# Expert block: the sig/weighed/glu pipeline and the ps_a banks go from two deep to four, with the semaphores re-counted

A Trainium2 kernel in raw Bass, reviewed for correctness before it was run.

## The reference

~~~python
import numpy as np
import jax
import jax.numpy as jnp
def _softmax(x, axis=-1):
    return jax.nn.softmax(x, axis=axis)
def _gelu(x):
    return jax.nn.gelu(x, approximate=True)
def _silu(x):
    return jax.nn.silu(x)
def _sigmoid(x):
    return jax.nn.sigmoid(x)
def _layernorm(x, axis=-1, eps=1e-05):
    m = jnp.mean(x, axis=axis, keepdims=True)
    v = jnp.var(x, axis=axis, keepdims=True)
    return (x - m) / jnp.sqrt(v + eps)
def _scatter_add(tgt, idx, src, axis=0):
    return tgt.at[idx].add(src)
def _segment_sum(src, seg, n):
    return jax.ops.segment_sum(src, seg, n)
kernel_name = 'mk_adaln_d1_jaxref_r8_8ff9f5'
def setup_inputs(seed: int=0):
    np.random.seed(seed)
    _w = jnp.asarray
    def _L0_attn_setup():
        import jax, jax.numpy as jnp
        import numpy as np
        EPS_RMS = 1e-06
        EPS_GN = 1e-05
        def rms_norm(x, w, eps=EPS_RMS):
            var = jnp.mean(x * x, axis=-1, keepdims=True)
            return w * (x * jax.lax.rsqrt(var + eps))
        key = jax.random.key(seed)
        B, T, D, H, LORA, F = (4, 256, 128, 16, 64, 512)
        dk = D // H
        ks = jax.random.split(key, 20)
        s = 0.02
        def n(k, shape, scale=s):
            return jax.random.normal(k, shape, dtype=jnp.float32) * scale
        return {'x': n(ks[0], (B, T, D), 1.0), 'ln1_w': jnp.ones((D,), jnp.float32), 'mu_r': jax.random.uniform(ks[1], (D,), jnp.float32), 'mu_k': jax.random.uniform(ks[2], (D,), jnp.float32), 'mu_v': jax.random.uniform(ks[3], (D,), jnp.float32), 'mu_w': jax.random.uniform(ks[4], (D,), jnp.float32), 'mu_g': jax.random.uniform(ks[5], (D,), jnp.float32), 'Wr': n(ks[6], (D, D)), 'Wk': n(ks[7], (D, D)), 'Wv': n(ks[8], (D, D)), 'Wg': n(ks[9], (D, D)), 'Wo': n(ks[10], (D, D)), 'w0': n(ks[11], (D,), 0.5), 'wA': n(ks[12], (D, LORA)), 'wB': n(ks[13], (LORA, D)), 'u': n(ks[14], (H, dk), 0.5), 'gn_w': jnp.ones((H, dk), jnp.float32), 'gn_b': jnp.zeros((H, dk), jnp.float32), 'ln2_w': jnp.ones((D,), jnp.float32), 'ffn_w1': n(ks[15], (D, F)), 'ffn_w2': n(ks[16], (F, D))}
    _L0_attn_in = _L0_attn_setup()
    def _L0_ffn_setup():
        import jax, jax.numpy as jnp
        import numpy as np
        TOP_K = 2
        EPS = 1e-09
        key = jax.random.key(seed)
        ks = jax.random.split(key, 6)
        B, T, D, H, E = (4, 256, 128, 256, 8)
        x = jax.random.normal(ks[0], (B, T, D), dtype=jnp.float32)
        Wg = jax.random.normal(ks[1], (E, D), dtype=jnp.float32) * 0.02
        W1 = jax.random.normal(ks[2], (E, 2 * H, D), dtype=jnp.float32) * 0.02
        b1 = jax.random.normal(ks[3], (E, 2 * H), dtype=jnp.float32) * 0.02
        Wo = jax.random.normal(ks[4], (D, H), dtype=jnp.float32) * 0.02
        bo = jax.random.normal(ks[5], (D,), dtype=jnp.float32) * 0.02
        return {'x': x, 'Wg': Wg, 'W1': W1, 'b1': b1, 'Wo': Wo, 'bo': bo}
    _L0_ffn_in = _L0_ffn_setup()
    _L0_c = _w((lambda *s: np.random.randn(*s).astype(np.float32) * 0.05)(8, 128))
    _L0_wmod = _w((lambda *s: np.random.randn(*s).astype(np.float32) * 0.05)(128, 6 * 128) * 128 ** (-0.5))
    _d = {'L0_attn_x': _L0_attn_in['x'], 'L0_attn_ln1_w': _L0_attn_in['ln1_w'], 'L0_attn_mu_r': _L0_attn_in['mu_r'], 'L0_attn_mu_k': _L0_attn_in['mu_k'], 'L0_attn_mu_v': _L0_attn_in['mu_v'], 'L0_attn_mu_w': _L0_attn_in['mu_w'], 'L0_attn_mu_g': _L0_attn_in['mu_g'], 'L0_attn_Wr': _L0_attn_in['Wr'], 'L0_attn_Wk': _L0_attn_in['Wk'], 'L0_attn_Wv': _L0_attn_in['Wv'], 'L0_attn_Wg': _L0_attn_in['Wg'], 'L0_attn_Wo': _L0_attn_in['Wo'], 'L0_attn_w0': _L0_attn_in['w0'], 'L0_attn_wA': _L0_attn_in['wA'], 'L0_attn_wB': _L0_attn_in['wB'], 'L0_attn_u': _L0_attn_in['u'], 'L0_attn_gn_w': _L0_attn_in['gn_w'], 'L0_attn_gn_b': _L0_attn_in['gn_b'], 'L0_attn_ln2_w': _L0_attn_in['ln2_w'], 'L0_attn_ffn_w1': _L0_attn_in['ffn_w1'], 'L0_attn_ffn_w2': _L0_attn_in['ffn_w2'], 'L0_ffn_Wg': _L0_ffn_in['Wg'], 'L0_ffn_W1': _L0_ffn_in['W1'], 'L0_ffn_b1': _L0_ffn_in['b1'], 'L0_ffn_Wo': _L0_ffn_in['Wo'], 'L0_ffn_bo': _L0_ffn_in['bo'], 'L0_c': _L0_c, 'L0_wmod': _L0_wmod}
    _x0 = _d['L0_attn_x']
    _d['L0_attn_x'] = jax.random.normal(jax.random.fold_in(jax.random.key(seed), 1), (8, 1024, 128), dtype=_x0.dtype)
    del _x0
    return _d
def reference(L0_attn_x, L0_attn_ln1_w, L0_attn_mu_r, L0_attn_mu_k, L0_attn_mu_v, L0_attn_mu_w, L0_attn_mu_g, L0_attn_Wr, L0_attn_Wk, L0_attn_Wv, L0_attn_Wg, L0_attn_Wo, L0_attn_w0, L0_attn_wA, L0_attn_wB, L0_attn_u, L0_attn_gn_w, L0_attn_gn_b, L0_attn_ln2_w, L0_attn_ffn_w1, L0_attn_ffn_w2, L0_ffn_Wg, L0_ffn_W1, L0_ffn_b1, L0_ffn_Wo, L0_ffn_bo, L0_c, L0_wmod):
    def _L0_attn_ref(x, ln1_w, mu_r, mu_k, mu_v, mu_w, mu_g, Wr, Wk, Wv, Wg, Wo, w0, wA, wB, u, gn_w, gn_b, ln2_w, ffn_w1, ffn_w2):
        import jax, jax.numpy as jnp
        import numpy as np
        EPS_RMS = 1e-06
        EPS_GN = 1e-05
        def rms_norm(x, w, eps=EPS_RMS):
            var = jnp.mean(x * x, axis=-1, keepdims=True)
            return w * (x * jax.lax.rsqrt(var + eps))
        B, T, D = x.shape
        H, dk = u.shape
        h = rms_norm(x, ln1_w)
        xx = jnp.pad(h[:, :-1], ((0, 0), (1, 0), (0, 0))) - h
        xr = h + xx * mu_r
        xk = h + xx * mu_k
        xv = h + xx * mu_v
        xw = h + xx * mu_w
        xg = h + xx * mu_g
        r = (xr @ Wr).reshape(B, T, H, dk)
        k = (xk @ Wk).reshape(B, T, H, dk)
        v = (xv @ Wv).reshape(B, T, H, dk)
        g = jax.nn.silu(xg @ Wg)
        w = w0 + jnp.tanh(xw @ wA) @ wB
        decay = jnp.exp(-jnp.exp(w)).reshape(B, T, H, dk)
        rT = jnp.moveaxis(r, 1, 0)
        kT = jnp.moveaxis(k, 1, 0)
        vT = jnp.moveaxis(v, 1, 0)
        dT = jnp.moveaxis(decay, 1, 0)
        def step(S, inps):
            rt, kt, vt, dt = inps
            kv = kt[..., :, None] * vt[..., None, :]
            o = jnp.einsum('bhk,bhkv->bhv', rt, S + u[None, :, :, None] * kv)
            S = dt[..., None] * S + kv
            return (S, o)
        S0 = jnp.zeros((B, H, dk, dk), x.dtype)
        _, oT = jax.lax.scan(step, S0, (rT, kT, vT, dT))
        o = jnp.moveaxis(oT, 0, 1)
        mean = jnp.mean(o, axis=-1, keepdims=True)
        var = jnp.var(o, axis=-1, keepdims=True)
        o = (o - mean) * jax.lax.rsqrt(var + EPS_GN) * gn_w + gn_b
        o = (o * g.reshape(B, T, H, dk)).reshape(B, T, D)
        x = x + o @ Wo
        h2 = rms_norm(x, ln2_w)
        x = x + jax.nn.gelu(h2 @ ffn_w1, approximate=False) @ ffn_w2
        return x
    def _L0_ffn_ref(x, Wg, W1, b1, Wo, bo):
        import jax, jax.numpy as jnp
        import numpy as np
        TOP_K = 2
        EPS = 1e-09
        E = Wg.shape[0]
        gate_logits = jnp.einsum('btd,ed->bte', x, Wg)
        gate_scores = jax.nn.softmax(gate_logits, axis=-1)
        topk_val, topk_idx = jax.lax.top_k(gate_scores, TOP_K)
        topk_val = topk_val / (topk_val.sum(axis=-1, keepdims=True) + EPS)
        comb = (jax.nn.one_hot(topk_idx, E, dtype=x.dtype) * topk_val[..., None]).sum(axis=-2)
        out = jnp.zeros_like(x)
        for e in range(E):
            h = jnp.einsum('btd,hd->bth', x, W1[e]) + b1[e]
            a, b = jnp.split(h, 2, axis=-1)
            g = a * jax.nn.sigmoid(b)
            eo = jnp.einsum('bth,dh->btd', g, Wo) + bo
            out = out + eo * comb[..., e:e + 1]
        return out
    x = L0_attn_x
    mod = (_silu(L0_c) @ L0_wmod).reshape(L0_c.shape[0], 6, 1, -1)
    sa, ca, ga, sb, cb, gb = (mod[:, 0], mod[:, 1], mod[:, 2], mod[:, 3], mod[:, 4], mod[:, 5])
    ga = (2 * (ga >= 0) - 1) * jnp.maximum(jnp.abs(ga), 0.25)
    gb = (2 * (gb >= 0) - 1) * jnp.maximum(jnp.abs(gb), 0.25)
    h = _layernorm(x, axis=-1) * (1 + ca) + sa
    x = x + ga * _L0_attn_ref(h, L0_attn_ln1_w, L0_attn_mu_r, L0_attn_mu_k, L0_attn_mu_v, L0_attn_mu_w, L0_attn_mu_g, L0_attn_Wr, L0_attn_Wk, L0_attn_Wv, L0_attn_Wg, L0_attn_Wo, L0_attn_w0, L0_attn_wA, L0_attn_wB, L0_attn_u, L0_attn_gn_w, L0_attn_gn_b, L0_attn_ln2_w, L0_attn_ffn_w1, L0_attn_ffn_w2)
    h = _layernorm(x, axis=-1) * (1 + cb) + sb
    x = x + gb * _L0_ffn_ref(h, L0_ffn_Wg, L0_ffn_W1, L0_ffn_b1, L0_ffn_Wo, L0_ffn_bo)
    return x
_drawn_inputs = setup_inputs
def setup_inputs(seed=0):
    import zlib
    import numpy as np
    out = dict(_drawn_inputs(seed))
    spreads = {'L0_attn_ln1_w': (1.0, 0.6),
     'L0_attn_gn_w': (1.0, 0.6),
     'L0_attn_gn_b': (0.0, 0.8),
     'L0_attn_ln2_w': (1.0, 0.6)}
    factors = {'L0_attn_mu_r': 8.0,
     'L0_attn_mu_k': 8.0,
     'L0_attn_mu_v': 8.0,
     'L0_attn_mu_w': 8.0,
     'L0_attn_mu_g': 8.0,
     'L0_attn_Wr': 8.0,
     'L0_attn_Wk': 8.0,
     'L0_attn_Wv': 8.0,
     'L0_attn_Wg': 8.0,
     'L0_attn_Wo': 8.0,
     'L0_attn_w0': 8.0,
     'L0_attn_wA': 8.0,
     'L0_attn_wB': 8.0,
     'L0_attn_u': 8.0,
     'L0_attn_ffn_w1': 4.154,
     'L0_attn_ffn_w2': 4.09,
     'L0_ffn_Wg': 8.0,
     'L0_ffn_W1': 8.0,
     'L0_ffn_b1': 64.0,
     'L0_ffn_Wo': 8.0,
     'L0_ffn_bo': 64.0}
    for name, (base, spread) in spreads.items():
        noise = np.random.default_rng([zlib.crc32(name.encode()), seed]).standard_normal(out[name].shape)
        drawn = base * np.exp(spread * noise) if base else spread * noise
        out[name] = jnp.asarray(drawn.astype(out[name].dtype))
    for name, factor in factors.items():
        out[name] = (out[name] * factor).astype(out[name].dtype)
    return out
~~~

## The kernel before

This version passed the check below.

Parts that the change does not touch are left out, as marked.

~~~python
from contextlib import ExitStack
import numpy as np
import concourse.bass as bass
from concourse import mybir
F32 = mybir.dt.float32
F32R = mybir.dt.float32r
ALU = mybir.AluOpType
ACT = mybir.ActivationFunctionType
AX_X = mybir.AxisListType.X
P = 128
EPS_LN = 1e-5
EPS_RMS = 1e-6
EPS_GN = 1e-5
EPS_TOPK = 1e-9
GATE_MIN = 0.25
class Signals:
    def __init__(self, nc, block, names, lists):
        self.by_name = {n: nc.alloc_semaphore(f"{block}_{n}") for n in names}
        for n, k in lists.items():
            self.by_name[n] = [nc.alloc_semaphore(f"{block}_{n}{i}") for i in range(k)]
    def __getitem__(self, name):
        return self.by_name[name]
# ... lines 23 to 33 left out
def build(nc, ins, out):
    x_in = ins["L0_attn_x"]
    B, T, D = x_in.shape
    H, DK = ins["L0_attn_u"].shape
    LORA = ins["L0_attn_wA"].shape[1]
    FF = ins["L0_attn_ffn_w1"].shape[1]
    E, H2, _ = ins["L0_ffn_W1"].shape
    HE = H2 // 2
    NT = 512
    NQ = NT // P
    TPB = T // NT
    TILES = B * TPB
    NF = FF // P
# ... lines 47 to 50 left out
    mods_dram = nc.dram_tensor("mods_scratch", (B, 6, D), F32, kind="Internal").ap()
    x2_dram = nc.dram_tensor("x2_scratch", (TILES, P, NQ, D), F32, kind="Internal").ap()
    h3_dram = nc.dram_tensor("h3_scratch", (TILES, P, NT), F32, kind="Internal").ap()
    comb_dram = nc.dram_tensor("comb_scratch", (TILES, NQ * E, P), F32, kind="Internal").ap()
    with ExitStack() as keep:
        csum_all = keep.enter_context(nc.sbuf_tensor("csum_all", [P, TILES * NQ], F32))
        ident = keep.enter_context(nc.sbuf_tensor("ident", [P, P], F32))
# ... lines 58 to 62 left out
def attention_block(nc, ins, x_rows, mods_dram, x2_dram, h3_dram, comb_dram, csum_all, ident,
                    B, D, H, DK, LORA, NF, E, NT, NQ, TPB, TILES):
    LAST = TILES - 1
    ORDER = [0, 2, 4, 6, 1, 3, 5, 7]
    STAGES = 6
    (ROW_LN1, ROW_MUR, ROW_MUK, ROW_MUV, ROW_MUW, ROW_MUG, ROW_W0, ROW_U, ROW_LN2, ROW_GNW, ROW_GNB) = range(11)
    NROWS = 11
    SA, A1, GA, SB, A2, GB = range(6)
    with ExitStack() as ctx:
        def sb(name, shape, dt=F32):
            return ctx.enter_context(nc.sbuf_tensor(name, shape, dt))
        def bank(name):
            return ctx.enter_context(nc.psum_tensor(name, [P, 512], F32))
# ... lines 76 to 229 left out
        def _(pool):
# ... lines 231 to 246 left out
            pool.wait_ge(s["mods_in"], 16)
            def rstd(src, tmp, dst, scale, eps, ready_in, tile, mid, done):
                after(pool, ready_in, tile)
                apart(pool, s["pool_passed"])
                pool.tensor_scalar(tmp[:], src, scale, eps, ALU.mult, ALU.add).then_inc(mid, 1)
                after(pool, mid, tile)
                pool.tensor_tensor(dst[:], tmp[:], minus_half[:], ALU.pow).then_inc(done, 1)
            def step(it, now, u, pair):
                f1, f2, m, k1, k2, k3 = stage_tiles(now)
                on = active(it)
                def products(idx):
# ... lines 258 to 269 left out
                    else:
                        after(pool, s["rs_ready"][idx], m - 1)
                        pool.tensor_tensor(dst[:, 0:1], rT[p][:, 0:1], state_end[:, j:j + 1], ALU.mult) \
                            .then_inc(s["rs_ready"][idx], 1)
                if on[4]:
# ... lines 275 to 289 left out
                if on[0]:
# ... lines 291 to 295 left out
                    apart(pool, s["pool_passed"])
                    pool.tensor_tensor(h_all[:, f1], h_all[:, f1], mod_row(SA, bt), ALU.add).then_inc(s["h_ready"], 1)
                if on[2]:
                    products(4)
                if on[5]:
# ... lines 301 to 306 left out
                    apart(pool, s["pool_passed"])
                    pool.tensor_tensor(h3[:], h3[:], mod_row(SB, bt), ALU.add).then_inc(s["h3_ready"], 1)
                if on[2]:
                    products(5)
# ... lines 311 to 316 left out
                if on[4]:
# ... lines 318 to 324 left out
                    after(pool, s["xre_loaded"][p], batch_of(pair, u, 4), 16, 16)
                    pool.tensor_tensor(x2[p][:], x2[p][:], xre[p][:], ALU.add).then_inc(s["x2_ready"], 1)
            run_pipeline(pool, step)
        @block.scalar
        def _(act):
# ... lines 330 to 343 left out
            act.wait_ge(s["setup_step"], 2)
            def sum_squares(src, room, dst, done):
                for q in range(NQ):
                    ins_ = act.activation(room[:, q, :], src[:, q, :], ACT.Square, accum_out=dst[:, q:q + 1])
                ins_.then_inc(done, 1)
            def scale_rows(dst, src, scale, done):
                for q in range(NQ):
                    ins_ = act.activation(dst[:, q, :], src[:, q, :], ACT.Copy, scale=scale[:, q:q + 1])
                ins_.then_inc(done, 1)
            def step(it, now, u, pair):
                f1, f2, m, k1, k2, k3 = stage_tiles(now)
                on = active(it)
                def gelu(c):
                    after(act, s["ffn1_ps"][c], k2)
                    after(act, s["ffn2_ps"], k2 - 1)
                    act.activation(gel[c][:], (ps_k2 if c % 2 == 0 else ps_g)[:], ACT.Gelu).then_inc(s["gelu_ready"][c], 1)
                if on[4]:
                    after(act, s["x1_ready"], k2)
# ... lines 362 to 385 left out
                if on[3]:
                    after(act, s["var_ready"], k1)
                    after(act, s["rsg_ready"], k1 - 1)
                    act.activation(sd_g[:], var_g[:], ACT.Sqrt, scale=1.0 / DK, bias=eps_gn[:]).then_inc(s["sd_ready"], 1)
                if on[4]:
                    after(act, s["h2T_ps"], k2)
# ... lines 392 to 409 left out
                if on[3]:
                    after(act, s["onT_ps"], k1)
                    after(act, s["ogated_ready"], k1 - 1)
                    act.activation(o_aff[:], ps_k1[:], ACT.Identity, scale=cols[:, ROW_GNW:ROW_GNW + 1],
                                   bias=cols[:, ROW_GNB:ROW_GNB + 1]).then_inc(s["oaff_ready"], 1)
                if on[4]:
                    gelu(2)
# ... lines 417 to 428 left out
                if on[1]:
                    p = 1 - u
                    after(act, s["w_ps"], f2)
                    act.activation(expw[:], ps_f[0][:], ACT.Exp, bias=cols[:, ROW_W0:ROW_W0 + 1]).then_inc(s["expw_ready"], 1)
                    after(act, s["expw_ready"], f2)
                    after(act, s["scan_ready"][DK - 1], f2 - 2)
# ... lines 435 to 459 left out
        def _(pe):
# ... lines 461 to 464 left out
            for i in range(2):
                pe.matmul(ps_f[i][0:B, 0:3 * P], c_cols[:], staged[:, 3 * i:3 * i + 3, :].rearrange("p a d -> p (a d)"),
                          start=True, stop=True).then_inc(s["mod_ps"], 1)
            pe.wait_ge(s["vectors_in"], 16 * NROWS)
            pe.transpose(ps_k2[:, 0:ROW_GNW], rows[:], ident[0:ROW_GNW, 0:ROW_GNW])
# ... lines 470 to 477 left out
            def step(it, now, u, pair):
                f1, f2, m, k1, k2, k3 = stage_tiles(now)
                on = active(it)
                def turn(dst, src, done):
                    for q in range(NQ):
                        mm = pe.transpose(dst[:, q * P:(q + 1) * P], src[:, q, :], ident[:])
                    mm.then_inc(done, 1)
                def spread_v(idx):
                    if not on[2]:
                        return
                    p, j = u, ORDER[idx]
                    if idx == 0:
                        after(pe, s["vhi_ready"], m)
                        after(pe, s["vlo_ready"], m)
                    after(pe, s["kv_ready"][(idx - 2) % DK], m if idx >= 2 else m - 1)
                    pe.matmul(ps_v[idx % 2][:], spread[:, j, :], vhi[p][:], start=True, stop=False)
                    pe.matmul(ps_v[idx % 2][:], spread[:, j, :], vlo[p][:], start=False, stop=True) \
                        .then_inc(s["spread_ps"][idx], 1)
                def reduce_heads(tile, p, half, done):
                    after(pe, s["rs_ready"][4 * half + 3], tile)
                    for quad in range(4):
                        mm = pe.matmul(ps_o[32 * quad:32 * quad + 32, :], reduce_w[:, half, :], rs_prod[p][quad][:],
                                       start=(half == 0), stop=(half == 1))
                    mm.then_inc(done, 1)
                def ffn1(c):
                    if not on[4]:
                        return
                    dst = ps_k2 if c % 2 == 0 else ps_g
                    if c == 0:
                        after(pe, s["h2T_ready"], k2)
                    elif c == 1:
                        after(pe, s["bonus_ready"], upto(k2 + 2))
                    else:
                        after(pe, s["gelu_ready"][c - 2], k2)
                    pe.matmul(dst[:], w1[:, c * P:(c + 1) * P], h2T[:], start=True, stop=True).then_inc(s["ffn1_ps"][c], 1)
                def project(dst, w, src, done):
                    pe.matmul(dst[:], w[:], src[:], start=True, stop=True).then_inc(done, 1)
                if on[3]:
                    reduce_heads(k1, 1 - u, 1, s["red_odd"])
# ... lines 517 to 522 left out
                if on[3]:
                    after(pe, s["o_ready"], k1)
                    after(pe, s["x1_ready"], k1 - 1)
                    for q in range(NQ):
                        mm = pe.matmul(ps_k1[:, q * P:(q + 1) * P], o_sum[:, q * P:(q + 1) * P], center_w[:],
                                       start=True, stop=True)
                    mm.then_inc(s["cen_ps"], 1)
                if on[1]:
                    after(pe, s["hn_ready"], f2)
# ... lines 532 to 534 left out
                if on[4]:
                    after(pe, s["h2_ready"], k2)
                    after(pe, s["logits_ready"], k2 - 2)
                    if it is not None:
                        after(pe, s["y_ready"], k2 - 1)
                    turn(ps_k2, h2, s["h2T_ps"])
# ... lines 541 to 565 left out
                if on[3]:
                    after(pe, s["ogated_ready"], k1)
                    after(pe, s["oaff_ready"], k1)
                    for q in range(NQ):
                        mm = pe.matmul(ps_k1[:, q * P:(q + 1) * P], o_gated[:, q * P:(q + 1) * P], wo[:],
                                       start=True, stop=True)
                    mm.then_inc(s["wo_ps"], 1)
                if on[1]:
                    after(pe, s["mixw_ready"], f2)
# ... lines 575 to 585 left out
                if on[4]:
                    after(pe, s["gelu_ready"][2], k2)
                    after(pe, s["gelu_ready"][3], k2)
                    for q in range(NQ):
                        for c in range(NF):
                            mm = pe.matmul(ps_k2[:, q * P:(q + 1) * P], gel[c][:, q * P:(q + 1) * P], w2[:, c, :],
                                           start=(c == 0), stop=(c == NF - 1))
                    mm.then_inc(s["ffn2_ps"], 1)
                if on[5]:
                    p = 1 - u
                    after(pe, s["h3_ready"], k3)
                    after(pe, s["y_ready"], upto(k3 + 1))
                    if it is not None:
                        after(pe, s["logits_ready"], k3 - 1)
                    turn(ps_k2, h3, s["h3T_ps"])
                    after(pe, s["h3T_ready"], k3)
                    for q in range(NQ):
                        mm = pe.matmul(ps_k2[:, q * P:(q + 1) * P], h3T[p][:, q * P:(q + 1) * P], gate_w[:],
                                       start=True, stop=True)
                    mm.then_inc(s["logits_ps"], 1)
            run_pipeline(pe, step)
            pe.wait_ge(s["comb_ready"], 1)
# ... lines 608 to 613 left out
        def _(dve):
            dve.wait_ge(s["ident_ready"], 1)
            dve.wait_ge(s["consts_ready"], 16)
            dve.tensor_reduce(head_of_key[:], ident[:].rearrange("p (h k) -> p h k", h=H), AX_X, ALU.add) \
                .then_inc(s["selectors_part"], 1)
            dve.tensor_reduce(head_of_val[:], ident[:].rearrange("p (j h) -> p h j", h=H), AX_X, ALU.add) \
                .then_inc(s["selectors_part"], 1)
            dve.wait_ge(s["selectors_part"], 2)
# ... lines 622 to 624 left out
            dve.scalar_tensor_tensor(out=center_w[:].rearrange("p (j h) -> p j h", h=H),
                                     in0=head_of_val[:].unsqueeze(1).broadcast_to([P, DK, H]), scalar=-1.0 / DK,
                                     in1=ident[:].rearrange("p (j h) -> p j h", h=H), op0=ALU.mult, op1=ALU.add)
            for j in range(DK):
                last = dve.tensor_copy(spread[:, j, :].rearrange("p (h k) -> p h k", h=H),
# ... lines 630 to 643 left out
            dve.scalar_tensor_tensor(out=pair_of[:, :, 2, :], in0=mod_sign, scalar=-1.0, in1=mod_abs,
                                     op0=ALU.add, op1=ALU.mult)
            dve.tensor_scalar(pair_of[:, :, 1, :], pair_of[:, :, 1, :], 1.0, None, ALU.add).then_inc(s["mod_ready"], 1)
            dve.wait_ge(s["cols_ready"], 1)
            dve.wait_ge(s["weights_in"], 16 * 6)
# ... lines 649 to 657 left out
            def token_stats(src, st, mv, done_stats, done_mv, tile, read_by):
                for q in range(NQ):
                    ins_ = dve.bn_stats(st[:, q, :], src[:, q, :])
                ins_.then_inc(done_stats, 1)
                after(dve, done_stats, tile)
                after(dve, read_by, tile - 1)
                apart(dve, s["dve_passed"])
                for q in range(NQ):
                    ins_ = dve.bn_aggr(mv[:, q, :], st[:, q, :])
                ins_.then_inc(done_mv, 1)
            def normalize(dst, src, mv, rs, done):
                for q in range(NQ):
                    ins_ = dve.tensor_scalar(dst[:, q, :], src[:, q, :], mv[:, q, 0:1], rs[:, q:q + 1],
                                             ALU.subtract, ALU.mult)
                ins_.then_inc(done, 1)
            def step(it, now, u, pair):
                f1, f2, m, k1, k2, k3 = stage_tiles(now)
                on = active(it)
                def mix(dst, p, row, done):
                    dve.scalar_tensor_tensor(out=dst[:], in0=xx[p][:], scalar=cols[:, row:row + 1],
                                             in1=hnT[p][:, 1:NT + 1], op0=ALU.mult, op1=ALU.add).then_inc(done, 1)
                def scan(idx):
                    if not on[2]:
                        return
                    p, j = u, ORDER[idx]
                    if idx == 0:
# ... lines 684 to 687 left out
                    if idx == 0:
                        after(dve, s["d_ready"], m)
                    after(dve, s["rs_ready"][(idx - 3) % DK], m if idx >= 3 else m - 1)
                    first = 0.0
                    if p == 1:
                        after(dve, s["rs_ready"][idx], m - 1)
                        first = state_end[:, j:j + 1]
                    dve.tensor_tensor_scan(state[idx % 3][:], dT[p][:], kv[idx % 2][:], first, ALU.mult, ALU.add) \
                        .then_inc(s["scan_ready"][idx], 1)
                scan(0)
                if on[3]:
# ... lines 699 to 701 left out
                    after(dve, s["cen_ps"], k1 - 1)
                    dve.tensor_tensor(o_sum[:], ps_o[:], bonus[p][:], ALU.add).then_inc(s["o_ready"], 1)
                if on[2]:
                    after(dve, s["hnT_ready"], m)
# ... lines 706 to 722 left out
                if on[2]:
                    after(dve, s["tanh_ready"], m)
                    dve.scalar_tensor_tensor(out=gate[u][:], in0=tanh_g[:], scalar=1.0, in1=ps_g[:],
                                             op0=ALU.add, op1=ALU.mult).then_inc(s["gate_set"], 1)
                if on[3]:
                    after(dve, s["osq_ready"], k1)
                    after(dve, s["sd_ready"], k1 - 1)
                    dve.tensor_reduce(var_g[:], o_sq[:].rearrange("p (q j h) -> p q h j", q=NQ, h=H), AX_X, ALU.add) \
                        .then_inc(s["var_ready"], 1)
                if on[1]:
# ... lines 733 to 780 left out
                if on[3]:
                    after(dve, s["wo_ps"], k1)
                    dve.tensor_tensor(h_all[:, k1], quarters(ps_k1[:]), h_all[:, k1], ALU.add).then_inc(s["x1_ready"], 1)
                scan(7)
                if on[4]:
                    after(dve, s["ffn2_ps"], k2)
                    after(dve, s["y_gated"], k2 - 1)
                    dve.tensor_tensor(y[:], quarters(ps_k2[:]), h_all[:, k2], ALU.add).then_inc(s["y_ready"], 1)
            run_pipeline(dve, step)
            G = TILES * NQ
# ... lines 791 to 793 left out
            second = ruk[:].rearrange("p (g e) -> p g e", e=E)
            comb = mixA[:].rearrange("p (g e) -> p g e", e=E)
            top = kv[1][:].rearrange("p (a g) -> p a g", g=G)
            count = [0]
            def done(ins_):
                count[0] += 1
                ins_.then_inc(s["route_step"], 1)
                dve.wait_ge(s["route_step"], count[0])
            def wide(ap):
                return ap.unsqueeze(2).broadcast_to([P, G, E])
            rank = expert_rank[:].unsqueeze(1).broadcast_to([P, G, E])
            MAXL, Z, P1, R1, P2, R2, DEN = range(7)
# ... lines 806 to 808 left out
            dve.wait_ge(s["exp_ready"], 1)
            done(dve.tensor_reduce(top[:, Z, :], lg, AX_X, ALU.add))
            done(dve.reciprocal(top[:, Z, :], top[:, Z, :]))
            done(dve.tensor_tensor(lg, lg, wide(top[:, Z, :]), ALU.mult))
            for value, place, mask in ((P1, R1, first), (P2, R2, second)):
# ... lines 814 to 816 left out
                done(dve.tensor_reduce(top[:, place, :], hit, AX_X, ALU.max))
                done(dve.tensor_tensor(mask, rank, wide(top[:, place, :]), ALU.is_equal))
                if value == P1:
                    done(dve.scalar_tensor_tensor(out=lg, in0=mask, scalar=-2.0, in1=lg, op0=ALU.mult, op1=ALU.add))
            done(dve.scalar_tensor_tensor(out=top[:, DEN, :], in0=top[:, P1, :], scalar=EPS_TOPK, in1=top[:, P2, :],
                                          op0=ALU.add, op1=ALU.add))
            done(dve.reciprocal(top[:, DEN, :], top[:, DEN, :]))
            done(dve.tensor_tensor(top[:, P1, :], top[:, P1, :], top[:, DEN, :], ALU.mult))
            done(dve.tensor_tensor(top[:, P2, :], top[:, P2, :], top[:, DEN, :], ALU.mult))
            done(dve.tensor_tensor(csum_all[:], top[:, P1, :], top[:, P2, :], ALU.add))
            done(dve.tensor_tensor(first, first, wide(top[:, P1, :]), ALU.mult))
            done(dve.tensor_tensor(second, second, wide(top[:, P2, :]), ALU.mult))
            dve.tensor_tensor(comb, first, second, ALU.add).then_inc(s["comb_ready"], 1)
    return s
def expert_block(nc, ins, out_rows, mods_dram, x2_dram, h3_dram, comb_dram, csum_all, ident,
                 B, D, E, HE, NH2, NT, NQ, TPB, TILES):
    UNITS = E * NH2
    HALF = UNITS // 2
    CH = 2 * NH2
    GB = 5
    PEELED = 3
    with ExitStack() as ctx:
        def sb(name, shape, dt=F32):
            return ctx.enter_context(nc.sbuf_tensor(name, shape, dt))
        def bank(name):
            return ctx.enter_context(nc.psum_tensor(name, [P, 512], F32))
        w_rows = sb("w_rows", [P, E, CH, P])
        w_hi, w_lo = sb("w_hi", [P, E, CH * P], F32R), sb("w_lo", [P, E, CH * P], F32R)
        b1_rows, b1_cols = sb("b1_rows", [E * CH, P]), sb("b1_cols", [P, E * CH])
        out_w_rows, out_w = sb("out_w_rows", [P, HE]), sb("out_w", [P, NH2, P])
        out_b = sb("out_b", [P, P])
        gb_all = sb("gb_all", [P, B, P])
        h3 = [sb(f"h3_in{i}", [P, NT]) for i in range(2)]
        x_hi, x_lo = ([sb(f"{n}{i}", [P, NT], F32R) for i in range(2)] for n in ("x_hi", "x_lo"))
        comb = [sb(f"comb{i}", [P, NQ, E, P]) for i in range(2)]
        x2 = [sb(f"x2_in{i}", [P, NQ, P]) for i in range(2)]
        sig = [sb(f"sig{i}", [P, NT]) for i in range(2)]
        weighed = [sb(f"weighed{i}", [P, NT]) for i in range(2)]
        glu = [sb(f"glu{i}", [P, NT]) for i in range(2)]
        total = [[sb(f"total{i}_{h}", [P, NT]) for h in range(NH2)] for i in range(2)]
        moe = sb("moe", [P, NQ, P])
        res = [sb(f"res{i}", [P, NQ, P]) for i in range(2)]
        ps_a, ps_b = ([bank(f"{n}{i}") for i in range(2)] for n in ("ps_a", "ps_b"))
        ps_w = bank("ps_w")
        s = Signals(nc, "experts", (
            "pool_passed small_in w_ps w_hi_ready w_lo_ready small_ps small_ready "
            "x_hi_ready x_lo_ready out_ps moe_ready moe_gated res_ready total_ready").split(),
            {"w_in": E, "h3_loaded": 2, "comb_loaded": 2, "x2e_loaded": 2, "stored": 2,
             "ab_ps": 2, "sig_ready": 2, "weighed_ready": 2, "glu_ready": 2, "added": 2})
        def run_tiles(eng, tile, first=None, last=None):
            if first:
                first()
            for n in range(PEELED):
                tile(n, n % 2, n // 2)
            with eng.Fori(0, (TILES - 1 - PEELED) // 2) as g:
                for u in range(2):
                    tile(g * 2 + (PEELED + u), 1 - u, g + (PEELED // 2 + u))
            tile(TILES - 1, 1, TILES // 2 - 1)
            if last:
                last()
        def unit(i):
            return i // NH2, i % NH2
        block = ctx.enter_context(nc.Block())
        @block.sync
        def _(sp):
            w_dram = ins["L0_ffn_W1"].rearrange("e (c p) d -> e p c d", p=P)
            for e in range(E):
                sp.dma_start(w_rows[:, e], w_dram[e]).then_inc(s["w_in"][e], 16)
            sp.dma_start(b1_rows[:], ins["L0_ffn_b1"].rearrange("e (c p) -> (e c) p", p=P)).then_inc(s["small_in"], 16)
            sp.dma_start(out_w_rows[:], ins["L0_ffn_Wo"]).then_inc(s["small_in"], 16)
            sp.dma_start(out_b[:], ins["L0_ffn_bo"].unsqueeze(0).broadcast_to([P, P])).then_inc(s["small_in"], 16)
            sp.dma_start(gb_all[:], mods_dram[:, GB, :].unsqueeze(0).broadcast_to([P, B, P])).then_inc(s["small_in"], 16)
            def load(n, p, b):
                after(sp, s["x_lo_ready"], n - 2)
                sp.dma_start(h3[p][:], h3_dram[n]).then_inc(s["h3_loaded"][p], 16)
                after(sp, s["weighed_ready"][1], n - 2, HALF, HALF)
                sp.dma_start(comb[p][:].rearrange("p q e t -> p (q e) t"),
                             comb_dram[n].unsqueeze(0).broadcast_to([P, NQ * E, P])).then_inc(s["comb_loaded"][p], 16)
                after(sp, s["res_ready"], n - 2)
                sp.dma_start(x2[p][:], x2_dram[n]).then_inc(s["x2e_loaded"][p], 16)
            def store(n, p):
                after(sp, s["res_ready"], n)
                sp.dma_start(out_rows[n], res[p][:]).then_inc(s["stored"][p], 16)
            def tile(n, p, b):
                if not isinstance(n, int) or n < TILES - 1:
                    load(n + 1, 1 - p, b)
                if not isinstance(n, int) or n > 0:
                    store(n - 1, 1 - p)
            run_tiles(sp, tile, first=lambda: load(0, 0, 0), last=lambda: store(TILES - 1, 1))
            for p in range(2):
                sp.wait_ge(s["stored"][p], 16 * (TILES // 2))
        @block.tensor
        def _(pe):
            for e in range(E):
# ... lines 911 to 913 left out
                for c in range(CH):
                    mm = pe.transpose(ps_a[e % 2][:, c * P:(c + 1) * P], w_rows[:, e, c, :], ident[:])
                mm.then_inc(s["w_ps"], 1)
            pe.wait_ge(s["small_in"], 64)
            pe.transpose(ps_b[0][:, 0:E * CH], b1_rows[:], ident[0:E * CH, 0:E * CH])
            for h in range(NH2):
                mm = pe.transpose(ps_b[0][:, (h + 1) * P:(h + 2) * P], out_w_rows[:, h * P:(h + 1) * P], ident[:])
            mm.then_inc(s["small_ps"], 1)
            pe.wait_ge(s["w_lo_ready"], E)
            pe.wait_ge(s["small_ready"], 2)
            def project(n, p):
                after(pe, s["total_ready"], n)
                after(pe, s["moe_ready"], n - 1)
                for q in range(NQ):
                    for h in range(NH2):
                        mm = pe.matmul(ps_w[:, q * P:(q + 1) * P], total[p][h][:, q * P:(q + 1) * P], out_w[:, h, :],
                                       start=(h == 0), stop=(h == NH2 - 1))
                mm.then_inc(s["out_ps"], 1)
            def tile(n, p, b):
                after(pe, s["x_hi_ready"], n)
                after(pe, s["x_lo_ready"], n)
                for i in range(UNITS):
                    e, h = unit(i)
                    for dst, c, free in ((ps_a, h, "glu_ready"), (ps_b, NH2 + h, "sig_ready")):
                        after(pe, s[free][i % 2], n, HALF, i // 2)
                        cs = slice(c * P, (c + 1) * P)
                        pe.matmul(dst[i % 2][:], w_hi[:, e, cs], x_hi[p][:], start=True, stop=False)
                        pe.matmul(dst[i % 2][:], w_hi[:, e, cs], x_lo[p][:], start=False, stop=False)
                        mm = pe.matmul(dst[i % 2][:], w_lo[:, e, cs], x_hi[p][:], start=False, stop=True)
                    mm.then_inc(s["ab_ps"][i % 2], 1)
                    if i == 3 and (not isinstance(n, int) or n > 0):
                        project(n - 1, 1 - p)
            run_tiles(pe, tile, last=lambda: project(TILES - 1, 1))
        @block.scalar
        def _(act):
            for e in range(E):
                act.wait_ge(s["w_ps"], e + 1)
                act.activation(w_hi[:, e, :], ps_a[e % 2][:], ACT.Copy).then_inc(s["w_hi_ready"], 1)
            act.wait_ge(s["small_ps"], 1)
            act.activation(b1_cols[:], ps_b[0][:, 0:E * CH], ACT.Copy).then_inc(s["small_ready"], 1)
            act.activation(out_w[:].rearrange("p h d -> p (h d)"), ps_b[0][:, P:(NH2 + 1) * P], ACT.Copy) \
                .then_inc(s["small_ready"], 1)
            act.wait_ge(s["small_ready"], 2)
            def split(n, p, b):
                after(act, s["h3_loaded"][p], b, 16, 16)
                after(act, s["ab_ps"][1], n - 2, HALF, HALF)
                act.activation(x_hi[p][:], h3[p][:], ACT.Copy).then_inc(s["x_hi_ready"], 1)
            def tile(n, p, b):
                for i in range(UNITS):
                    e, h = unit(i)
                    bias = e * CH + NH2 + h
                    after(act, s["ab_ps"][i % 2], n, HALF, i // 2 + 1)
                    after(act, s["weighed_ready"][i % 2], n, HALF, i // 2)
                    act.activation(sig[i % 2][:], ps_b[i % 2][:], ACT.Sigmoid, bias=b1_cols[:, bias:bias + 1]) \
                        .then_inc(s["sig_ready"][i % 2], 1)
                    if i == UNITS // 2 and (not isinstance(n, int) or n < TILES - 1):
                        split(n + 1, 1 - p, b + p)
            run_tiles(act, tile, first=lambda: split(0, 0, 0))
        @block.gpsimd
        def _(pool):
            def finish(n, p, b):
                after(pool, s["moe_ready"], n)
                after(pool, s["stored"][p], b - 1, 16, 16)
                apart(pool, s["pool_passed"])
                pool.tensor_tensor(res[p][:], moe[:], gb_all[:, b, :].unsqueeze(1).broadcast_to([P, NQ, P]), ALU.mult) \
                    .then_inc(s["moe_gated"], 1)
                after(pool, s["moe_gated"], n)
                after(pool, s["x2e_loaded"][p], b, 16, 16)
                pool.tensor_tensor(res[p][:], res[p][:], x2[p][:], ALU.add).then_inc(s["res_ready"], 1)
            def tile(n, p, b):
                after(pool, s["comb_loaded"][p], b, 16, 16)
                for i in range(UNITS):
                    e, h = unit(i)
                    after(pool, s["sig_ready"][i % 2], n, HALF, i // 2 + 1)
                    after(pool, s["glu_ready"][i % 2], n, HALF, i // 2)
                    pool.tensor_tensor(weighed[i % 2][:].rearrange("p (q t) -> p q t", q=NQ),
                                       sig[i % 2][:].rearrange("p (q t) -> p q t", q=NQ),
                                       comb[p][:, :, e, :], ALU.mult).then_inc(s["weighed_ready"][i % 2], 1)
                    if i == 6 and (not isinstance(n, int) or n > 0):
                        finish(n - 1, 1 - p, b - 1 + p)
            pool.wait_ge(s["small_in"], 64)
            run_tiles(pool, tile, last=lambda: finish(TILES - 1, 1, TILES // 2 - 1))
        @block.vector
        def _(dve):
            for e in range(E):
                dve.wait_ge(s["w_hi_ready"], e + 1)
                dve.tensor_tensor(w_lo[:, e, :], ps_a[e % 2][:], w_hi[:, e, :].bitcast(F32), ALU.subtract) \
                    .then_inc(s["w_lo_ready"], 1)
            dve.wait_ge(s["small_in"], 64)
            dve.wait_ge(s["small_ready"], 2)
            def split(n, p, b):
                after(dve, s["x_hi_ready"], n)
                after(dve, s["ab_ps"][1], n - 2, HALF, HALF)
                dve.tensor_tensor(x_lo[p][:], h3[p][:], x_hi[p][:].bitcast(F32), ALU.subtract).then_inc(s["x_lo_ready"], 1)
            def bias_out(n, p, b):
                after(dve, s["out_ps"], n)
                after(dve, s["moe_gated"], n - 1)
                for q in range(NQ):
                    at = n * NQ + q
                    ins_ = dve.scalar_tensor_tensor(out=moe[:, q, :], in0=out_b[:], scalar=csum_all[:, at:at + 1] if isinstance(at, int) else csum_all[:, bass.ds(at, 1)],
                                                    in1=ps_w[:, q * P:(q + 1) * P], op0=ALU.mult, op1=ALU.add)
                ins_.then_inc(s["moe_ready"], 1)
            def tile(n, p, b):
                def add(i):
                    e, h = unit(i)
                    after(dve, s["glu_ready"][i % 2], n, HALF, i // 2 + 1)
                    ins_ = dve.tensor_tensor(total[p][h][:], total[p][h][:], glu[i % 2][:], ALU.add)
                    ins_.then_inc(s["total_ready"] if i == UNITS - 1 else s["added"][i % 2], 1)
                for i in range(UNITS):
                    e, h = unit(i)
                    bias = e * CH + h
                    after(dve, s["weighed_ready"][i % 2], n, HALF, i // 2 + 1)
                    if e == 0:
                        after(dve, s["out_ps"], n - 2)
                    elif i == NH2 + 1:
                        after(dve, s["total_ready"], n - 1)
                    else:
                        after(dve, s["added"][i % 2], n, HALF - 1 - i % 2, i // 2 - 1)
                    dve.scalar_tensor_tensor(out=(total[p][h] if e == 0 else glu[i % 2])[:], in0=ps_a[i % 2][:],
                                             scalar=b1_cols[:, bias:bias + 1], in1=weighed[i % 2][:],
                                             op0=ALU.add, op1=ALU.mult).then_inc(s["glu_ready"][i % 2], 1)
                    if i - 1 >= NH2:
                        add(i - 1)
                    if i == 6 and (not isinstance(n, int) or n > 0):
                        bias_out(n - 1, 1 - p, b)
                    if i == UNITS // 2 + 1 and (not isinstance(n, int) or n < TILES - 1):
                        split(n + 1, 1 - p, b + p)
                add(UNITS - 1)
            run_tiles(dve, tile, first=lambda: split(0, 0, 0), last=lambda: bias_out(TILES - 1, 1, 0))
_INS = ["L0_attn_x", "L0_attn_ln1_w", "L0_attn_mu_r", "L0_attn_mu_k", "L0_attn_mu_v", "L0_attn_mu_w", "L0_attn_mu_g",
        "L0_attn_Wr", "L0_attn_Wk", "L0_attn_Wv", "L0_attn_Wg", "L0_attn_Wo", "L0_attn_w0", "L0_attn_wA", "L0_attn_wB",
        "L0_attn_u", "L0_attn_gn_w", "L0_attn_gn_b", "L0_attn_ln2_w", "L0_attn_ffn_w1", "L0_attn_ffn_w2",
        "L0_ffn_Wg", "L0_ffn_W1", "L0_ffn_b1", "L0_ffn_Wo", "L0_ffn_bo", "L0_c", "L0_wmod"]
def kernel(**inputs):
    import concourse.bacc as bacc
    from concourse.bass_utils import run_bass_kernel_spmd
    nc = bacc.Bacc("TRN2", target_bir_lowering=False, num_devices=1)
    arrays, args = {}, {}
    for name in _INS:
        a = np.ascontiguousarray(inputs[name])
        arrays[f"in_{name}"] = a
        args[name] = nc.dram_tensor(f"in_{name}", a.shape, mybir.dt.from_np(a.dtype), kind="ExternalInput").ap()
    shape = inputs["L0_attn_x"].shape
    out = nc.dram_tensor("out_0", shape, F32, kind="ExternalOutput").ap()
    build(nc, args, out)
    r = run_bass_kernel_spmd(nc, [arrays], core_ids=[0])
    return r.results[0]["out_0"]
~~~

## The change

The expert block lets the engines run further apart by giving `sig`, `weighed`, `glu` and the PSUM banks of the `a` half four slots each, while the `b` half keeps two banks. The tensor engine now issues the sigmoid half first and signals each half on its own semaphore, `b_ps` and `a_ps`, so ScalarE can start before the other half is done. Waits on four-slot semaphores count `TURN` (4) per tile instead of `HALF` (8). The running sums in `total` get explicit waits on their previous write, and the output projection, bias and gating of the previous tile move to later units.

~~~diff
--- before.py
+++ after.py
@@ -831,8 +831,10 @@
 def expert_block(nc, ins, out_rows, mods_dram, x2_dram, h3_dram, comb_dram, csum_all, ident,
                  B, D, E, HE, NH2, NT, NQ, TPB, TILES):
     UNITS = E * NH2
     HALF = UNITS // 2
+    DEPTH = 4
+    TURN = UNITS // DEPTH
     CH = 2 * NH2
     GB = 5
     PEELED = 3
     with ExitStack() as ctx:
@@ -849,21 +851,21 @@
         h3 = [sb(f"h3_in{i}", [P, NT]) for i in range(2)]
         x_hi, x_lo = ([sb(f"{n}{i}", [P, NT], F32R) for i in range(2)] for n in ("x_hi", "x_lo"))
         comb = [sb(f"comb{i}", [P, NQ, E, P]) for i in range(2)]
         x2 = [sb(f"x2_in{i}", [P, NQ, P]) for i in range(2)]
-        sig = [sb(f"sig{i}", [P, NT]) for i in range(2)]
-        weighed = [sb(f"weighed{i}", [P, NT]) for i in range(2)]
-        glu = [sb(f"glu{i}", [P, NT]) for i in range(2)]
+        sig = [sb(f"sig{i}", [P, NT]) for i in range(DEPTH)]
+        weighed = [sb(f"weighed{i}", [P, NT]) for i in range(DEPTH)]
+        glu = [sb(f"glu{i}", [P, NT]) for i in range(DEPTH)]
         total = [[sb(f"total{i}_{h}", [P, NT]) for h in range(NH2)] for i in range(2)]
         moe = sb("moe", [P, NQ, P])
         res = [sb(f"res{i}", [P, NQ, P]) for i in range(2)]
-        ps_a, ps_b = ([bank(f"{n}{i}") for i in range(2)] for n in ("ps_a", "ps_b"))
+        ps_a, ps_b = ([bank(f"{n}{i}") for i in range(k)] for n, k in (("ps_a", DEPTH), ("ps_b", 2)))
         ps_w = bank("ps_w")
         s = Signals(nc, "experts", (
             "pool_passed small_in w_ps w_hi_ready w_lo_ready small_ps small_ready "
             "x_hi_ready x_lo_ready out_ps moe_ready moe_gated res_ready total_ready").split(),
             {"w_in": E, "h3_loaded": 2, "comb_loaded": 2, "x2e_loaded": 2, "stored": 2,
-             "ab_ps": 2, "sig_ready": 2, "weighed_ready": 2, "glu_ready": 2, "added": 2})
+             "b_ps": 2, "added": 2, "a_ps": DEPTH, "sig_ready": DEPTH, "weighed_ready": DEPTH, "glu_ready": DEPTH})
         def run_tiles(eng, tile, first=None, last=None):
             if first:
                 first()
             for n in range(PEELED):
@@ -888,9 +890,9 @@
             sp.dma_start(gb_all[:], mods_dram[:, GB, :].unsqueeze(0).broadcast_to([P, B, P])).then_inc(s["small_in"], 16)
             def load(n, p, b):
                 after(sp, s["x_lo_ready"], n - 2)
                 sp.dma_start(h3[p][:], h3_dram[n]).then_inc(s["h3_loaded"][p], 16)
-                after(sp, s["weighed_ready"][1], n - 2, HALF, HALF)
+                after(sp, s["weighed_ready"][-1], n - 2, TURN, TURN)
                 sp.dma_start(comb[p][:].rearrange("p q e t -> p (q e) t"),
                              comb_dram[n].unsqueeze(0).broadcast_to([P, NQ * E, P])).then_inc(s["comb_loaded"][p], 16)
                 after(sp, s["res_ready"], n - 2)
                 sp.dma_start(x2[p][:], x2_dram[n]).then_inc(s["x2e_loaded"][p], 16)
@@ -928,21 +930,23 @@
                     for h in range(NH2):
                         mm = pe.matmul(ps_w[:, q * P:(q + 1) * P], total[p][h][:, q * P:(q + 1) * P], out_w[:, h, :],
                                        start=(h == 0), stop=(h == NH2 - 1))
                 mm.then_inc(s["out_ps"], 1)
+            def product(dst, e, c, p):
+                cs = slice(c * P, (c + 1) * P)
+                pe.matmul(dst[:], w_hi[:, e, cs], x_hi[p][:], start=True, stop=False)
+                pe.matmul(dst[:], w_hi[:, e, cs], x_lo[p][:], start=False, stop=False)
+                return pe.matmul(dst[:], w_lo[:, e, cs], x_hi[p][:], start=False, stop=True)
             def tile(n, p, b):
                 after(pe, s["x_hi_ready"], n)
                 after(pe, s["x_lo_ready"], n)
                 for i in range(UNITS):
                     e, h = unit(i)
-                    for dst, c, free in ((ps_a, h, "glu_ready"), (ps_b, NH2 + h, "sig_ready")):
-                        after(pe, s[free][i % 2], n, HALF, i // 2)
-                        cs = slice(c * P, (c + 1) * P)
-                        pe.matmul(dst[i % 2][:], w_hi[:, e, cs], x_hi[p][:], start=True, stop=False)
-                        pe.matmul(dst[i % 2][:], w_hi[:, e, cs], x_lo[p][:], start=False, stop=False)
-                        mm = pe.matmul(dst[i % 2][:], w_lo[:, e, cs], x_hi[p][:], start=False, stop=True)
-                    mm.then_inc(s["ab_ps"][i % 2], 1)
-                    if i == 3 and (not isinstance(n, int) or n > 0):
+                    after(pe, s["sig_ready"][(i - 2) % DEPTH], n, TURN, (i - 2) // DEPTH + 1)
+                    product(ps_b[i % 2], e, NH2 + h, p).then_inc(s["b_ps"][i % 2], 1)
+                    after(pe, s["glu_ready"][i % DEPTH], n, TURN, i // DEPTH)
+                    product(ps_a[i % DEPTH], e, h, p).then_inc(s["a_ps"][i % DEPTH], 1)
+                    if i == 5 and (not isinstance(n, int) or n > 0):
                         project(n - 1, 1 - p)
             run_tiles(pe, tile, last=lambda: project(TILES - 1, 1))
         @block.scalar
         def _(act):
@@ -955,18 +959,18 @@
                 .then_inc(s["small_ready"], 1)
             act.wait_ge(s["small_ready"], 2)
             def split(n, p, b):
                 after(act, s["h3_loaded"][p], b, 16, 16)
-                after(act, s["ab_ps"][1], n - 2, HALF, HALF)
+                after(act, s["a_ps"][-1], n - 2, TURN, TURN)
                 act.activation(x_hi[p][:], h3[p][:], ACT.Copy).then_inc(s["x_hi_ready"], 1)
             def tile(n, p, b):
                 for i in range(UNITS):
                     e, h = unit(i)
                     bias = e * CH + NH2 + h
-                    after(act, s["ab_ps"][i % 2], n, HALF, i // 2 + 1)
-                    after(act, s["weighed_ready"][i % 2], n, HALF, i // 2)
-                    act.activation(sig[i % 2][:], ps_b[i % 2][:], ACT.Sigmoid, bias=b1_cols[:, bias:bias + 1]) \
-                        .then_inc(s["sig_ready"][i % 2], 1)
+                    after(act, s["b_ps"][i % 2], n, HALF, i // 2 + 1)
+                    after(act, s["weighed_ready"][i % DEPTH], n, TURN, i // DEPTH)
+                    act.activation(sig[i % DEPTH][:], ps_b[i % 2][:], ACT.Sigmoid, bias=b1_cols[:, bias:bias + 1]) \
+                        .then_inc(s["sig_ready"][i % DEPTH], 1)
                     if i == UNITS // 2 and (not isinstance(n, int) or n < TILES - 1):
                         split(n + 1, 1 - p, b + p)
             run_tiles(act, tile, first=lambda: split(0, 0, 0))
         @block.gpsimd
@@ -983,14 +987,14 @@
             def tile(n, p, b):
                 after(pool, s["comb_loaded"][p], b, 16, 16)
                 for i in range(UNITS):
                     e, h = unit(i)
-                    after(pool, s["sig_ready"][i % 2], n, HALF, i // 2 + 1)
-                    after(pool, s["glu_ready"][i % 2], n, HALF, i // 2)
-                    pool.tensor_tensor(weighed[i % 2][:].rearrange("p (q t) -> p q t", q=NQ),
-                                       sig[i % 2][:].rearrange("p (q t) -> p q t", q=NQ),
-                                       comb[p][:, :, e, :], ALU.mult).then_inc(s["weighed_ready"][i % 2], 1)
-                    if i == 6 and (not isinstance(n, int) or n > 0):
+                    after(pool, s["sig_ready"][i % DEPTH], n, TURN, i // DEPTH + 1)
+                    after(pool, s["glu_ready"][i % DEPTH], n, TURN, i // DEPTH)
+                    pool.tensor_tensor(weighed[i % DEPTH][:].rearrange("p (q t) -> p q t", q=NQ),
+                                       sig[i % DEPTH][:].rearrange("p (q t) -> p q t", q=NQ),
+                                       comb[p][:, :, e, :], ALU.mult).then_inc(s["weighed_ready"][i % DEPTH], 1)
+                    if i == 11 and (not isinstance(n, int) or n > 0):
                         finish(n - 1, 1 - p, b - 1 + p)
             pool.wait_ge(s["small_in"], 64)
             run_tiles(pool, tile, last=lambda: finish(TILES - 1, 1, TILES // 2 - 1))
         @block.vector
@@ -1002,9 +1006,9 @@
             dve.wait_ge(s["small_in"], 64)
             dve.wait_ge(s["small_ready"], 2)
             def split(n, p, b):
                 after(dve, s["x_hi_ready"], n)
-                after(dve, s["ab_ps"][1], n - 2, HALF, HALF)
+                after(dve, s["a_ps"][-1], n - 2, TURN, TURN)
                 dve.tensor_tensor(x_lo[p][:], h3[p][:], x_hi[p][:].bitcast(F32), ALU.subtract).then_inc(s["x_lo_ready"], 1)
             def bias_out(n, p, b):
                 after(dve, s["out_ps"], n)
                 after(dve, s["moe_gated"], n - 1)
@@ -1015,27 +1019,30 @@
                 ins_.then_inc(s["moe_ready"], 1)
             def tile(n, p, b):
                 def add(i):
                     e, h = unit(i)
-                    after(dve, s["glu_ready"][i % 2], n, HALF, i // 2 + 1)
-                    ins_ = dve.tensor_tensor(total[p][h][:], total[p][h][:], glu[i % 2][:], ALU.add)
+                    after(dve, s["glu_ready"][i % DEPTH], n, TURN, i // DEPTH + 1)
+                    if i - NH2 < NH2:
+                        after(dve, s["glu_ready"][i - NH2], n, TURN, 1)
+                    else:
+                        after(dve, s["added"][i % 2], n, HALF - 1 - i % 2, i // 2 - 1)
+                    ins_ = dve.tensor_tensor(total[p][h][:], total[p][h][:], glu[i % DEPTH][:], ALU.add)
                     ins_.then_inc(s["total_ready"] if i == UNITS - 1 else s["added"][i % 2], 1)
                 for i in range(UNITS):
                     e, h = unit(i)
                     bias = e * CH + h
-                    after(dve, s["weighed_ready"][i % 2], n, HALF, i // 2 + 1)
+                    after(dve, s["a_ps"][i % DEPTH], n, TURN, i // DEPTH + 1)
+                    after(dve, s["weighed_ready"][i % DEPTH], n, TURN, i // DEPTH + 1)
                     if e == 0:
                         after(dve, s["out_ps"], n - 2)
-                    elif i == NH2 + 1:
+                    elif i == NH2:
                         after(dve, s["total_ready"], n - 1)
-                    else:
-                        after(dve, s["added"][i % 2], n, HALF - 1 - i % 2, i // 2 - 1)
-                    dve.scalar_tensor_tensor(out=(total[p][h] if e == 0 else glu[i % 2])[:], in0=ps_a[i % 2][:],
-                                             scalar=b1_cols[:, bias:bias + 1], in1=weighed[i % 2][:],
-                                             op0=ALU.add, op1=ALU.mult).then_inc(s["glu_ready"][i % 2], 1)
+                    dve.scalar_tensor_tensor(out=(total[p][h] if e == 0 else glu[i % DEPTH])[:], in0=ps_a[i % DEPTH][:],
+                                             scalar=b1_cols[:, bias:bias + 1], in1=weighed[i % DEPTH][:],
+                                             op0=ALU.add, op1=ALU.mult).then_inc(s["glu_ready"][i % DEPTH], 1)
                     if i - 1 >= NH2:
                         add(i - 1)
-                    if i == 6 and (not isinstance(n, int) or n > 0):
+                    if i == 8 and (not isinstance(n, int) or n > 0):
                         bias_out(n - 1, 1 - p, b)
                     if i == UNITS // 2 + 1 and (not isinstance(n, int) or n < TILES - 1):
                         split(n + 1, 1 - p, b + p)
                 add(UNITS - 1)
~~~

## The check

The check is the build for the chip, then a run in the instruction-level simulator with its race detector on. The run must end, and the outputs must be finite and agree with the reference within bounds. The ways it can end:

A. it passes
B. a data race: two accesses to the same memory (SBUF, PSUM or DRAM) that nothing orders, a PSUM bank conflict among them
C. a semaphore race: a wait that different increments can meet, or an increment or clear that is not ordered with a wait and can change what the wait sees
D. deadlock or hang: instructions wait on each other for ever, whether the build finds the cycle, the simulator stops, or the run times out
E. NaN or inf turns up in an output or on the way
F. wrong values: finite, but they differ from the reference by more than the check allows
G. a read of memory that was never written or still holds another tile's data, or an access out of bounds
H. the build refuses the kernel: no space, an operand or instruction that the hardware rules do not allow, or a check of the builder such as low-precision accumulation
I. the chip stops the program with an error

## The review, before the run

The sizes are UNITS = 16, NH2 = 2, HALF = 8, DEPTH = 4, TURN = 4 and TILES = 16. The helper `after` is not shown; its uses imply a wait for tile × per + offset, skipped at zero or below.

**Space.** PSUM holds 4 `ps_a`, 2 `ps_b` and 1 `ps_w`, so 7 of the 8 banks the Trainium skill's PSUM page gives. SBUF gains six 2 KiB tiles, for about 140 KiB per partition. The expert block's semaphores go from 40 to 50. The attention block's count is not visible, but it returns `s`, which suggests release.

**ps_b.** PE writes unit i after `s["sig_ready"][(i - 2) % DEPTH], n, TURN, (i - 2) // DEPTH + 1`.
- i=0 gives sig_ready[2] ≥ 4n, which is unit 14 of tile n-1.
- i=1 gives sig_ready[3] ≥ 4n, which is unit 15.
- i=2 gives sig_ready[0] ≥ 4n+1, which is unit 0.

ACT reads after b_ps[i%2] ≥ 8n + i//2 + 1, with eight increments per tile. Safe.

**ps_a.** PE waits for glu_ready[i%4] ≥ 4n + i//4, the DVE read of unit i-4. Since `a` now follows `b`, the old path through `weighed_ready` no longer proves `a` finished. The new `after(dve, s["a_ps"][i % DEPTH], ...)` covers that. Setup use of banks 0 and 1 is closed by the `w_lo_ready` wait.

**sig and weighed.** ACT waits for weighed_ready of unit i-4, and Pool waits for sig_ready of unit i and glu_ready of unit i-4. Each of these semaphores has one incrementing engine and four increments per slot per tile.

**glu overwritten on DVE, the place of least trust.** The old wait before each multiply is gone. `stt(i)` overwrites what `add(i-4)` read.
- For i ≥ 6, add(i-2), issued one trip earlier, waits on `added` for add(i-4).
- For i = 4 and 5, the last readers are add(12) and add(13) of the previous tile. Its add(14) and add(15) waited for them.
- For i = 2 and 3, the readers are add(14) and add(15). `elif i == NH2` waits on total_ready of n-1, signalled by add(15), and add(14) precedes it in the same queue. `project` already relied on that order for `total[p][0]`.

**total, read after write on one engine.** The skill's VectorE page says program order alone does not make this safe. add(2) and add(3) wait for glu_ready[0] and glu_ready[1] ≥ 4n+1, the multiplies that seeded `total`. Later adds wait for added[i%2] ≥ n(7 - i%2) + i//2 - 1. Unit 14 gives 7n+6, where add(12) is the sixth even add. Unit 15 gives 6n+6, where add(13) is the sixth odd one. Increments per tile are 7 and 6, with add(15) going to `total_ready`. Reuse of `total[p]` waits for out_ps of n-2.

**x_hi, x_lo, comb.** Both splits wait for a_ps[3] ≥ 4(n-2)+4. That is A(15), PE's last product of the tile. The `comb` load waits for weighed_ready[3] at unit 15. Safe.

**Deadlock.** The unit graph is acyclic: B(i) needs sig(i-2), sig(i) needs B(i) and weighed(i-4), weighed(i) needs stt(i-4), and A(i) needs stt(i-4).
- `project(n-1)` follows A(5), which needs only stt(1).
- `bias_out` follows stt(8) and needs that project; its `moe_gated` wait is met in Pool's previous tile.
- `finish` follows weighed(11), which needs stt(7), and then needs bias_out after stt(8), which needs weighed(8).
- SP issues the h3 and comb loads before it blocks on `res_ready`, so ACT's split at unit 8 is fed.

**Loop edges.** The peeled tiles 0–2, the looped tiles 3–14 and tile 15 use the same formulas. Tile 0 yields zero or negative waits, as before.

**Uninitialised reads and numerics.** glu[0] and glu[1] are first read at add(4) and add(5), after being written. The three matmuls per product and the order of the sums are unchanged.

What remains is hidden code: `after`, `apart` and the release of semaphores. `apart` still stands in `finish`.

Chances: A 89%, B 4%, C 1%, D 2%, E 0.5%, F 1%, G 0.5%, H 1.5%, I 0.5%.
Forecast: A.

## The result

The version passed the check.

## Why

With UNITS = 16, DEPTH = 4 and TURN = 4, every four-slot semaphore gets four increments per tile from one engine. The waits below assume that `after(sem, n, per, add)` waits for n × per + add. The body of that helper is not printed, but its uses fit.

**The ps_a read.** The tensor engine now issues the `b` product before the `a` product. The path from `b_ps` through `sig_ready` and `weighed_ready` therefore says nothing about the `a` product of the same unit. The order comes from `after(dve, s["a_ps"][i % DEPTH], n, TURN, i // DEPTH + 1)`. Without that line VectorE could read a `ps_a` bank still being written (not run).

**The banks on the way back.** For `ps_a`, unit i waits for the VectorE read of unit i-4 through `glu_ready`. For `ps_b` the depth is two while `sig_ready` has four slots, so the wait names `s["sig_ready"][(i - 2) % DEPTH]` with `(i - 2) // DEPTH + 1`. At i = 0 that is slot 2 at 4n, unit 14 of the previous tile. At i = 2 it is slot 0 at 4n + 1. The index `i % DEPTH` with `i // DEPTH` would wait for the read of unit i-4 only, and leave unit i-2 unordered in the same bank (not run).

**The running sums.** The old multiply waited on `added`; the new one does not, and each add carries its own wait. add(2) and add(3) wait for `s["glu_ready"][i - NH2], n, TURN, 1`, the two multiplies that seed `total`. Later adds wait for `added[i % 2]`. The even slot gets seven increments per tile and the odd slot six, since the last add signals `total_ready`. `HALF - 1 - i % 2` gives 7 and 6.

**Overwriting glu.** The multiply of unit i ≥ 6 comes after add(i-2), which waited for add(i-4), the last reader of that slot. Units 4 and 5 follow add(12) and add(13) of the previous tile, for which add(14) and add(15) waited. Units 2 and 3 rest on `elif i == NH2` and its `total_ready` wait, signalled by add(15). add(14) stands before it in the same queue. The earlier version relied on that same completion order when `project` read `total[p][0]`, and it passed. Leaving the test at `NH2 + 1` would have let unit 2 write `glu[2]` with no wait that covers add(14) (not run).

**The moved positions.** In tile n, `project` stands after A(5), `bias_out` after the multiply of unit 8, and `finish` after weighed(11). `finish` waits for `bias_out`, and the multiply of unit 8 ahead of it needs weighed(8). So `finish` must stand at unit 8 or later. Left at 6 while `bias_out` moved to 8, Pool would wait before weighed(7) and VectorE would stop for weighed(7) before reaching `bias_out`, a hang (not run). Of tile n's multiplies, `project` depends on none later than that of unit 1, well before `bias_out`.

**Tile buffers.** `a_ps[-1]` and `weighed_ready[-1]` are slot 3, which unit 15 signals, so both still mark the end of a tile.

One pass does not show which of these waits are strictly needed, nor whether the deeper pipeline is faster.

## On a chip

A pass leaves open whether add(15)'s signal on `total_ready` always covers the earlier add(14) on the chip; the code relies on it, and the Trainium skill's PSUM page calls the VectorE queue strict FIFO, which supports it. Speed on the chip is also open: the skill's SBUF page says VectorE instructions with two SBUF inputs, such as the adds, contend with GpSimd instructions that read SBUF.

## The review in hindsight

The forecast was right. The step that decided it was following the removed `added` wait to its two duties, the order of the sums in `total` and the reuse of `glu`, and finding a replacement for each. The counts "7n+6" and "6n+6" for units 14 and 15 close the first duty. The split into units 2 and 3, 4 and 5, and 6 upward closes the second.

It also saw that reversing the two products removes an implied order: "the old path through `weighed_ready` no longer proves `a` finished". It then named the new `a_ps` wait that restores it.

The deadlock paragraph placed `project`, `bias_out` and `finish` against the units they need. It could have stated the bound this gives, that `finish` must not stand before unit 8, but its chain already contains it. The remaining doubt was placed on helpers whose bodies are not printed, which was fair.

## What to carry to other kernels

When a ring of buffers is deepened, recompute for every wait the slot, the increments per pass and the offset. Take special care where a ring of one depth is guarded by a semaphore of another depth.
When two products get separate signals or change places, list the orders that the joint signal gave for nothing and find a line for each.
When a wait is removed, ask what else it ordered: program order alone does not make a same-engine read after write on VectorE safe, as the skill's VectorE page states.
When cross-engine steps are moved within a loop, check that none is placed ahead of work which its own wait depends on.
